# A change to a kernel

A Trainium2 kernel in raw Bass. Each change is traced through the code before it is run; then its result is given, and at the end why.

## The inputs

From the reference program:

~~~python
kernel_name = 'mk_hybrid_d1_jaxref_r8_64b8ea'
~~~

The reference program's inputs, by name, type and shape:

~~~text
L0_attn_a_embeddings: float32 [8, 512, 128]
L0_attn_a_W_Q: float32 [128, 128]
L0_attn_a_W_K: float32 [128, 128]
L0_attn_a_W_V: float32 [128, 128]
L0_attn_b_ln1_w: float32 [128]
L0_attn_b_ln1_b: float32 [128]
L0_attn_b_ln2_w: float32 [128]
L0_attn_b_ln2_b: float32 [128]
L0_attn_b_att_tmk: float32 [1, 1, 128]
L0_attn_b_att_tmv: float32 [1, 1, 128]
L0_attn_b_att_tmr: float32 [1, 1, 128]
L0_attn_b_time_decay: float32 [128]
L0_attn_b_time_first: float32 [128]
L0_attn_b_Wk: float32 [128, 128]
L0_attn_b_Wv: float32 [128, 128]
L0_attn_b_Wr: float32 [128, 128]
L0_attn_b_Wo: float32 [128, 128]
L0_attn_b_ffn_tmk: float32 [1, 1, 128]
L0_attn_b_ffn_tmr: float32 [1, 1, 128]
L0_attn_b_Wkey: float32 [512, 128]
L0_attn_b_Wrec: float32 [128, 128]
L0_attn_b_Wval: float32 [128, 512]
L0_ffn_Wg: float32 [128, 32]
L0_ffn_W1: float32 [32, 128, 64]
L0_ffn_W2: float32 [32, 64, 128]
L0_ffn_W3: float32 [32, 128, 64]
L0_ffn_Ws1: float32 [128, 128]
L0_ffn_Ws2: float32 [128, 128]
L0_ffn_Ws3: float32 [128, 128]
~~~

## The kernel

This version passes the check below. Parts that the changes do not touch are left out, as marked.

~~~python
from contextlib import ExitStack
import concourse.bass as bass
from concourse import mybir
ALU = mybir.AluOpType
ACT = mybir.ActivationFunctionType
AX_X = mybir.AxisListType.X
F32 = mybir.dt.float32
F32R = mybir.dt.float32r
BF16 = mybir.dt.bfloat16
P = 128
B = 8
S = 512
D = 128
T = S // P
E = 32
H = 64
TOP_K = 4
CAPACITY = 4 * (B * S * TOP_K) // E
PAIRS = E * H // P
UNITS = PAIRS + 1
GROUPS = 4
# ... lines 22 to 38 stand in the diff
MASKED = -1.0e30
NEVER = -1.0e38
BASE = 1
# ... lines 42 to 49 stand in the diff
            return ctx.enter_context(nc.sbuf_tensor(name, shape, dt))
        def bank(name, dt=F32):
            return ctx.enter_context(nc.psum_tensor(name, [P, 512], dt))
        def sem(name):
            return ctx.enter_context(nc.semaphore(name))
        def wide(ap):
            return ap.rearrange("p t d -> p (t d)")
# ... lines 57 to 59 left out
        vec = sb("vec", [P, 11])
        wg = sb("wg", [P, E])
        w1h = sb("w1h", [P, UNITS, P], F32R)
        w1l = sb("w1l", [P, UNITS, P], F32R)
        w3h = sb("w3h", [P, UNITS, P], F32R)
        w3l = sb("w3l", [P, UNITS, P], F32R)
        key_h = sb("key_h", [P, FB * P], F32R)
# ... lines 67 to 72 stand in the diff
        causal_b = sb("causal_b", [P, P], BF16)
        tri_b = sb("tri_b", [P, P], BF16)
        ones_b = sb("ones_b", [P, P], BF16)
        minus_half = sb("minus_half", [P, 2 * T])
# ... lines 77 to 84 left out
        a_v = sb("a_v", [P, T, D])
# ... lines 86 to 108 left out
        r_wT = sb("r_wT", [E, S])
        m_xh = sb("m_xh", [P, 2, S], F32R)
        m_xl = sb("m_xl", [P, 2, S], F32R)
        m_wb = sb("m_wb", [P, GRING * GP, S])
# ... lines 113 to 121 stand in the diff
        t_xk = sb("t_xk", [P, S])
        t_xv = sb("t_xv", [P, S])
        t_xr = sb("t_xr", [P, S])
        t_k = sb("t_k", [P, S])
        t_v = sb("t_v", [P, S])
        t_r = sb("t_r", [P, S])
# ... lines 128 to 148 stand in the diff
        t_st, t_mv = sb("t_st", [P, T, 6]), sb("t_mv", [P, T, 2])
        t_ve, t_rs = sb("t_ve", [P, 2 * T]), sb("t_rs", [P, 2 * T])
        pa = [bank("pa0"), bank("pa1")]
        pb = [bank("pb0"), bank("pb1")]
        py = bank("py")
        pq = bank("pq")
        pu, pv = bank("pu"), bank("pv")
        w_scratch = nc.dram_tensor("w_scratch", [2 * B, GROUPS, GP, 2, S], F32, kind="Internal").ap()
        names = (
            "in_x0 in_x1 in_xr in_am in_vec in_wg in_w1 in_w3 in_w2 in_mt in_key "
            "c_pool c_dve c_dec0 c_dec c_qkm_ps c_qkm "
            "a_stats a_mvs a_vedone a_rstd a_xn a_tr a_xT a_gps a_vps a_g a_v a_s a_mx a_nm a_exp a_pT a_pTs a_o a_ri a_add "
# ... lines 161 to 167 stand in the diff
            "out_done stats_seen"
        ).split()
        sig = {n: sem("s_" + n) for n in names}
        wb_first = [sem(f"s_wb_first{p}") for p in range(GP)]
        wb_in = [sem(f"s_wb_in{j}") for j in range(GROUPS)]
        def wait(eng, name, value):
            if not (isinstance(value, int) and value <= 0):
                eng.wait_ge(sig[name], value)
        def done(n):
            return n + BASE
# ... lines 178 to 180 left out
        def layer_of(q):
            return (0 if q < B else 1) if isinstance(q, int) else (0 if q.max_val < B else 1)
        def sequence(q):
            return q if layer_of(q) == 0 else q - B
        def sequence_before(g):
            if isinstance(g, int):
                return (g - 1) % B
# ... lines 188 to 195 stand in the diff
            eng.wait_ge(sig["m_h"], done(PAIRS * g + p + 1))
        def front(step):
            step(att=1, pro=0, lead=5)
        def is_late(g):
# ... lines 200 to 226 stand in the diff
            return pq if tmix is None and cmix is None else pv
        def router_bank(cmix):
            return pq if cmix is None else pv
        @block.sync
        def _(sp):
            sp.dma_start(chunk(0), xv[0]).then_inc(sig["in_x0"], 16)
            sp.dma_start(w_stage[:, 0:PAIRS, :], w1_in).then_inc(sig["in_w1"], 16)
            sp.dma_start(w_stage[:, PAIRS:2 * PAIRS, :], w3_in).then_inc(sig["in_w3"], 16)
# ... lines 235 to 240 stand in the diff
                sp.dma_start(chunk(c), xv[c]).then_inc(sig["in_xr"], 16)
            for name in ("m_v", "m_h", "m_y", "m_x"):
                sp.sem_inc(sig[name], BASE)
            def spread_weights(q):
                sp.wait_ge(sig["r_wT"], q + 1)
                sp.dma_start(w_scratch[q].rearrange("j a h s -> (j a h) s"), r_wT[:, :]).then_inc(sig["w_out"], 16)
                sp.wait_ge(sig["w_out"], 16 * q + 16)
                for j in range(GROUPS):
                    if j >= GRING:
                        sp.wait_ge(sig["m_h"], done(PAIRS * q + GP * (j - GRING + 1)))
                    elif isinstance(q, int) and q == 0:
                        sp.wait_ge(sig["c_wl"], 2)
                    else:
                        sp.wait_ge(sig["m_h"], done(PAIRS * (q - 1) + GP * (GROUPS - GRING + j + 1)))
                    at = GP * (j % GRING)
                    if isinstance(q, int) and q == 0 and j == 0:
                        for p in range(GP):
                            for h in range(2):
                                sp.dma_start(m_wb[H * h:H * (h + 1), p, :],
                                             w_scratch[q, j, p, h, :].partition_broadcast(H)).then_inc(wb_first[p], 16)
                        continue
                    for h in range(2):
                        sp.dma_start(m_wb[H * h:H * (h + 1), at:at + GP, :],
                                     w_scratch[q, j, :, h, :].partition_broadcast(H)).then_inc(wb_in[j], 16)
            def store(c):
                sp.wait_ge(sig["m_x"], done(B + c + 1))
                sp.dma_start(ov[c], chunk(c)).then_inc(sig["out_done"], 16)
# ... lines 268 to 275 left out
            sp.wait_ge(sig["out_done"], 16 * B)
        @block.gpsimd
        def _(pool):
# ... lines 279 to 292 left out
            def rsqrt(out, in_, ready, n, signal):
                pool.wait_ge(sig[ready], n)
                pool.tensor_tensor(out, in_, minus_half[:, 0:out.shape[1]], ALU.pow).then_inc(sig[signal], 1)
            def unit(g, p):
                if p == PAIRS:
                    return
                if isinstance(g, int) and g == 0 and p < GP:
                    pool.wait_ge(wb_first[p], 32)
# ... lines 301 to 308 stand in the diff
                pool.wait_ge(sig["c_wh"], loaded[1])
                pool.tensor_tensor(low[:, blocks, :], src, high[:, blocks, :].bitcast(F32),
                                   ALU.subtract).then_inc(sig["c_wl"], 1)
            def pro_step(q, slot):
                if slot == 2:
                    rsqrt(r_rs[:, :], r_ve[:, :], "r_vedone", q + 1, "r_rstd")
                if slot == 6:
                    pool.wait_ge(sig["r_xT"], q + 1)
                    pool.wait_ge(sig["m_xh"], q + 1)
                    pool.tensor_tensor(m_xl[:, q % 2, :], r_xT[:, :], m_xh[:, q % 2, :].bitcast(F32),
                                       ALU.subtract).then_inc(sig["m_xl"], 1)
            def time_step(m, slot):
                if slot == 0:
                    rsqrt(t_rs[:, :], t_ve[:, :], "t_ve", 2 * m + 2, "t_rstd")
                if slot == 4:
                    pool.wait_ge(sig["t_h"], m + 1)
                    pool.tensor_tensor(t_d[:, :], t_h[:, 1:1 + S], t_h[:, 0:S], ALU.subtract).then_inc(sig["t_d"], 1)
                if slot == 8:
# ... lines 327 to 333 stand in the diff
                    pool.wait_ge(sig["t_expb"], m + 1)
                    pool.tensor_tensor(t_n2[:, :], t_eb[:, 1, :], t_v[:, :], ALU.mult).then_inc(sig["t_n2"], 1)
            def channel_step(m, slot):
                if slot == 10:
                    pool.wait_ge(sig["t_u2"], m + 1)
                    pool.wait_ge(sig["t_u"], m + 1)
                    pool.tensor_tensor(wide(chunk(m)), wide(chunk(m)), wide(t_u2[:, :, :]), ALU.add)\
# ... lines 341 to 343 left out
                if slot == 6:
                    pool.wait_ge(sig["f_h"], m + 1)
                    pool.tensor_tensor(f_d[:, :], f_h[:, 1:1 + S], f_h[:, 0:S], ALU.subtract).then_inc(sig["f_d"], 1)
            def iteration(g=None, att=None, tmix=None, cmix=None, pro=None, lead=0):
                for slot in range(-lead, UNITS + 1):
# ... lines 349 to 356 stand in the diff
                        channel_step(cmix, slot)
                    if tmix is not None:
                        time_step(tmix, slot)
                    if pro is not None:
                        pro_step(pro, slot + lead)
            iteration(att=0)
            split_weights(slice(0, PAIRS), w1h, w1l, w_stage[:, 0:PAIRS, :], ("in_w1", 1))
            split_weights(slice(0, PAIRS), w3h, w3l, w_stage[:, PAIRS:2 * PAIRS, :], ("in_w3", 2))
            split_weights(slice(0, PAIRS), w2h, w2l, w2_stage, ("in_w2", 3))
            split_weights(slice(PAIRS, UNITS), w1h, w1l, mt[:, M_S1:M_S1 + 1, :], ("in_mt", 4))
            split_weights(slice(PAIRS, UNITS), w3h, w3l, mt[:, M_S3:M_S3 + 1, :], ("in_mt", 5))
            split_weights(slice(PAIRS, UNITS), w2h, w2l, mt[:, M_S2:M_S2 + 1, :], ("in_mt", 6))
            pool.wait_ge(sig["in_key"], 16)
            pool.wait_ge(sig["c_wh"], 7)
            pool.tensor_tensor(key_l[:, :], key_stage, key_h[:, :].bitcast(F32), ALU.subtract).then_inc(sig["c_wl"], 1)
# ... lines 372 to 378 left out
            iteration(B, tmix=3, cmix=2, pro=B + 1)
            for g in range(B + 1, 2 * B - 3):
                iteration(g, tmix=g - (B - 3), cmix=g - (B - 2), pro=g + 1)
            iteration(2 * B - 3, cmix=B - 1, pro=2 * B - 2)
# ... lines 383 to 389 stand in the diff
            act.dma_start(vec[:, :], vecs).then_inc(sig["in_vec"], 16)
            act.wait_ge(sig["in_vec"], 16)
            act.activation(decay[:, :], vec[:, DECAY:DECAY + 1], ACT.Exp).then_inc(sig["c_dec0"], 1)
            act.wait_ge(sig["c_qkm_ps"], 1)
            act.activation(qk_m[:, :], pv[:, 0:D], ACT.Copy).then_inc(sig["c_qkm"], 1)
            def unit(g, p, late):
                k = UNITS * g + p
                act.wait_ge(sig["m_a"], k + 1)
                if not (isinstance(k, int) and k < 2):
                    act.wait_ge(sig["m_v"], done(k) if p == 0 else done(k - 1))
                if p not in TANH_UNITS[late]:
                    ins = act.activation(m_th[:, p % 2, :], pa[p % 2][:, :], ACT.Silu)
                else:
                    ins = act.activation(m_th[:, p % 2, :], pa[p % 2][:, :], ACT.Tanh, scale=0.5)
                ins.then_inc(sig["m_th"], 1)
            def att_step(n, slot):
                if slot == 4:
                    act.wait_ge(sig["a_tr"], n + 1)
                    act.activation(a_xT[:, 0:S], pu[:, :], ACT.Copy).then_inc(sig["a_xT"], 1)
                if slot == 7:
                    act.wait_ge(sig["a_gps"], n + 1)
                    act.activation(a_g[:, :], pv[:, :], ACT.Copy).then_inc(sig["a_g"], 1)
                    act.wait_ge(sig["a_vps"], n + 1)
                    act.activation(wide(a_v[:, :, :]), pu[:, :], ACT.Copy).then_inc(sig["a_v"], 1)
# ... lines 414 to 424 left out
            def att_exp(n, i, tiles, at):
                act.wait_ge(sig["a_nm"], 3 * n + i + 1)
                wait(act, "a_pT", 3 * n + i)
                for t, o in zip(tiles, at):
                    ins = act.activation(a_p[:, o:o + P * (t + 1)], pv[:, o:o + P * (t + 1)], ACT.Exp,
                                         bias=a_nm[:, t:t + 1], scale=SCALE, accum_out=a_sum[:, t:t + 1])
                ins.then_inc(sig["a_exp"], 1)
            def turn_probs(n, i, blocks):
                act.wait_ge(sig["a_pT"], 3 * n + i + 1)
                act.activation(a_pT[:, 0:P * blocks], pu[:, 0:P * blocks], ACT.Copy).then_inc(sig["a_pTs"], 1)
            def pro_step(q, slot, cmix):
# ... lines 436 to 439 left out
                if slot == 7:
                    act.wait_ge(sig["r_tr"], q + 1)
                    act.activation(r_xT[:, :], router_bank(cmix)[:, :], ACT.Copy).then_inc(sig["r_xT"], 1)
                    act.activation(m_xh[:, q % 2, :], router_bank(cmix)[:, :], ACT.Copy).then_inc(sig["m_xh"], 1)
                if slot == 9:
                    act.wait_ge(sig["r_lg"], q + 1)
                    act.activation(wide(r_ex[:, :, :]), wide(r_lg[:, :, :]), ACT.Exp).then_inc(sig["r_ex"], 1)
                if slot == 14:
                    act.wait_ge(sig["r_wTps"], q + 1)
                    wait(act, "w_out", 16 * q)
                    act.activation(r_wT[:, :], pq[0:E, :], ACT.Copy).then_inc(sig["r_wT"], 1)
            def time_step(m, slot):
# ... lines 452 to 455 left out
                if slot == 4:
                    vectors_loaded()
                    wait(act, "t_u2", m)
                    normalise(t_u, chunk(m), t_rs[:, 0:T], t_nm[:, 0:T], "t_u")
                    act.wait_ge(sig["t_tr"], m + 1)
                    act.activation(t_h[:, 1:1 + S], pq[:, :], ACT.Identity, bias=vec[:, LN1_B:LN1_B + 1],
                                   scale=vec[:, LN1_W:LN1_W + 1]).then_inc(sig["t_h"], 1)
                if slot == 8:
                    act.wait_ge(sig["t_kps"], m + 1)
                    act.activation(t_k[:, :], pq[:, :], ACT.Copy).then_inc(sig["t_k"], 1)
                if slot == 9:
                    act.wait_ge(sig["t_vps"], m + 1)
                    act.activation(t_v[:, :], pq[:, :], ACT.Copy).then_inc(sig["t_v"], 1)
                if slot == 11:
                    act.wait_ge(sig["t_rps"], m + 1)
                    act.activation(t_r[:, :], pq[:, :], ACT.Tanh, scale=0.5).then_inc(sig["t_r"], 1)
                if slot == 10:
                    act.wait_ge(sig["t_a0"], m + 1)
                    act.wait_ge(sig["t_a1"], m + 1)
                    act.activation(wide(t_ea[:, :, :]), wide(t_ea[:, :, :]), ACT.Exp).then_inc(sig["t_expa"], 1)
                    act.wait_ge(sig["t_b0"], m + 1)
                    act.wait_ge(sig["t_b1"], m + 1)
                    act.activation(wide(t_eb[:, :, :]), wide(t_eb[:, :, :]), ACT.Exp).then_inc(sig["t_expb"], 1)
            def channel_step(m, slot):
                if slot == 8:
                    act.wait_ge(sig["f_xk"], 2 * m + 1)
                    act.activation(f_xh[:, :], f_xk[:, :], ACT.Copy).then_inc(sig["f_xh"], 1)
# ... lines 483 to 485 left out
                if slot == 7:
                    act.wait_ge(sig["f_tr"], m + 1)
                    act.activation(f_h[:, 1:1 + S], pu[:, :], ACT.Identity, bias=vec[:, LN2_B:LN2_B + 1],
                                   scale=vec[:, LN2_W:LN2_W + 1]).then_inc(sig["f_h"], 1)
                if slot == 10:
# ... lines 491 to 497 stand in the diff
                    relu_square(m, 2, pu)
                if slot == 15:
                    relu_square(m, 3, pv)
# ... lines 501 to 507 left out
            def normalise(dst, src, rs, nm, signal):
                for t in range(T):
                    ins = act.activation(dst[:, t, :], src[:, t, :], ACT.Identity, bias=nm[:, t:t + 1],
# ... lines 511 to 525 stand in the diff
                act.wait_ge(sig["m_y"], done(UNITS * g))
                act.activation(m_y[:, :], py[:, :], ACT.Copy).then_inc(sig["m_ys"], 1)
            def iteration(g=None, att=None, tmix=None, cmix=None, pro=None, late=False, lead=0):
                for slot in range(-lead, UNITS + 1):
                    if g is not None and slot < UNITS:
                        unit(g, slot, late)
                        split_high(*unit_before(g, slot, SPLIT_LAG))
                    if slot == 3:
                        out_copy(g)
                    if att is not None:
                        att_step(att, slot)
                    if cmix is not None:
                        channel_step(cmix, slot)
                    if pro is not None:
                        pro_step(pro, slot + lead, cmix)
                    if tmix is not None:
# ... lines 542 to 556 left out
            for p in range(UNITS - SPLIT_LAG, UNITS):
# ... lines 558 to 560 left out
        def _(pe):
# ... lines 562 to 564 left out
            def turn(ps, src, signal):
                for t in range(T):
                    ins = pe.transpose(ps[:, P * t:P * (t + 1)], src[:, t, :], ident[:, :])
                ins.then_inc(sig[signal], 1)
            def unit(g, p):
                k = UNITS * g + p
                if p == 0:
                    pe.wait_ge(sig["m_xl"], g + 1)
                    pe.wait_ge(sig["m_xh"], g + 1)
                lag = 1 if p == 0 else 2
                before = unit_before(g, p, lag)
                if by_tanh(*before):
                    wait(pe, "m_v", done(k + 1 - lag))
                else:
                    wait(pe, "m_th", k + 1 - lag)
                up(pa[p % 2], w1h, w1l, g, p).then_inc(sig["m_a"], 1)
                wait(pe, "m_v", done(k + 1 - lag))
                up(pb[p % 2], w3h, w3l, g, p).then_inc(sig["m_b"], 1)
            def up(ps, high, low, g, p):
                xh, xl = m_xh[:, g % 2, :], m_xl[:, g % 2, :]
                pe.matmul(ps[:, :], high[:, p, :], xh, start=True, stop=False)
                pe.matmul(ps[:, :], high[:, p, :], xl, start=False, stop=False)
                return pe.matmul(ps[:, :], low[:, p, :], xh, start=False, stop=True)
            def out_product(g, p):
# ... lines 589 to 597 stand in the diff
            def out_step(g, slot):
                if slot >= LAG:
                    out_product(g, slot - LAG)
                elif not (isinstance(g, int) and g == 0):
                    out_product(g - 1, UNITS - LAG + slot)
            def out_turn(g, ps, q=None):
                if g is None or (isinstance(g, int) and g == 0):
                    return
                pe.wait_ge(sig["m_ys"], g)
                if q is not None:
                    pe.wait_ge(sig["r_wT"], q)
                for t in range(T):
                    ins = pe.transpose(ps[:, P * t:P * (t + 1)], m_y[:, P * t:P * (t + 1)], ident[:, :])
                ins.then_inc(sig["m_yT"], 1)
            def att_step(n, slot, n_chunk, n_chunk_in_pv):
                if slot == 3:
                    pe.wait_ge(sig["a_xn"], n + 1)
                    turn(pu, a_xn, "a_tr")
                if slot == 6:
                    pe.wait_ge(sig["c_qkm"], 1)
                    pe.wait_ge(sig["a_xT"], n + 1)
                    if n_chunk is not None and n_chunk_in_pv:
                        pe.wait_ge(sig["m_x"], done(n_chunk))
                    pe.matmul(pv[:, :], qk_m[:, :], a_xT[:, 0:S], start=True, stop=True).then_inc(sig["a_gps"], 1)
                    for t in range(T):
                        ins = pe.matmul(pu[:, P * t:P * (t + 1)], a_xT[:, P * t:P * (t + 1)], am[:, 2, :],
# ... lines 624 to 628 left out
                if slot == 10:
                    pe.wait_ge(sig["a_v"], n + 1)
# ... lines 631 to 643 left out
            def scores(n, tiles, at):
                for t, o in zip(tiles, at):
# ... lines 646 to 650 left out
            def probs(n, i, blocks):
                pe.wait_ge(sig["a_exp"], 3 * n + i + 1)
                wait(pe, "a_add", 3 * n + i)
                for j in range(blocks):
                    ins = pe.transpose(pu[:, P * j:P * (j + 1)], a_p[:, P * j:P * (j + 1)], ident[:, :])
                ins.then_inc(sig["a_pT"], 1)
            def values(n, i, tiles, at):
                pe.wait_ge(sig["a_pTs"], 3 * n + i + 1)
                for t, o in zip(tiles, at):
# ... lines 660 to 663 left out
            def pro_step(q, slot, tmix, cmix):
                ps = router_bank(cmix)
                if slot == 6:
                    pe.wait_ge(sig["r_xn"], q + 1)
                    if cmix is not None:
                        pe.wait_ge(sig["m_x"], done(q - 1))
                    elif tmix is not None:
                        pe.wait_ge(sig["t_h"], tmix + 1)
                    elif not (isinstance(q, int) and q < 2):
                        pe.wait_ge(sig["m_x"], done(q - 1))
                    else:
                        wait(pe, "r_wT", q)
# ... lines 676 to 700 left out
            def time_step(m, slot, q, cmix):
                if slot == 4:
                    pe.wait_ge(sig["t_hn"], m + 1)
                    pe.wait_ge(sig["r_wT"], q)
                    wait(pe, "t_u2", m)
                    turn(pq, t_hn, "t_tr")
                if slot == 8:
                    pe.wait_ge(sig["t_xk"], 3 * m + 3)
                    if cmix is None:
                        pe.wait_ge(sig["r_lg"], q + 1)
                    pe.matmul(pq[:, :], mt[:, M_K, :], t_xk[:, :], start=True, stop=True).then_inc(sig["t_kps"], 1)
                if slot == 9:
                    pe.wait_ge(sig["t_k"], m + 1)
                    pe.matmul(pq[:, :], mt[:, M_V, :], t_xv[:, :], start=True, stop=True).then_inc(sig["t_vps"], 1)
                if slot == 10:
                    pe.wait_ge(sig["t_v"], m + 1)
                    pe.matmul(pq[:, :], mt[:, M_R, :], t_xr[:, :], start=True, stop=True).then_inc(sig["t_rps"], 1)
            def channel_step(m, slot, q):
# ... lines 719 to 740 left out
                if slot == 12:
                    pe.wait_ge(sig["f_tr2"], m + 1)
# ... lines 743 to 758 left out
            def iteration(g=None, att=None, tmix=None, cmix=None, pro=None, lead=0):
                for slot in range(-lead, UNITS):
# ... lines 761 to 765 left out
                    if att is not None:
                        att_step(att, slot, g, tmix is not None)
                    if cmix is not None:
                        channel_step(cmix, slot, cmix + B - 1)
                    if pro is not None:
                        pro_step(pro, slot + lead, tmix, cmix)
                    if tmix is not None:
# ... lines 773 to 791 left out
            for p in range(UNITS - LAG, UNITS):
# ... lines 793 to 795 left out
        def _(dve):
            for ap, value in ((r_p[:, :, E:E + TOP_K], -1.0), (r_carry[:, :], 0.0), (t_h[:, 0:1], 0.0),
                              (t_pp[:, 0:1], NEVER), (t_aa[:, 0:1], 0.0), (t_bb[:, 0:1], 0.0)):
# ... lines 799 to 812 left out
            def shifts(dst, mv, rs, signal):
                dve.scalar_tensor_tensor(out=dst, in0=mv[:, :, 0], scalar=-1.0, in1=rs, op0=ALU.mult,
                                         op1=ALU.mult).then_inc(sig[signal], 1)
            def normalise(dst, src, mv, rs, signal):
                for t in range(T):
                    ins = dve.tensor_scalar(dst[:, t, :], src[:, t, :], mv[:, t, 0:1], rs[:, t:t + 1],
                                            ALU.subtract, ALU.mult)
                ins.then_inc(sig[signal], 1)
            def unit(g, p, late):
                def wait_place():
# ... lines 823 to 833 stand in the diff
                if p not in TANH_UNITS[late]:
# ... lines 835 to 841 stand in the diff
                count = len(tanh) * (g - before) + tanh.index(p) + 1
                dve.scalar_tensor_tensor(out=m_th[:, r, :], in0=m_th[:, r, :], scalar=1.0, in1=pa[r][:, :],
                                         op0=ALU.add, op1=ALU.mult).then_inc(sig[through], 1)
                low()
# ... lines 846 to 852 stand in the diff
                    return
                c = sequence_before(g)
                dve.wait_ge(sig["m_yT"], g)
                dve.tensor_tensor(wide(chunk(c)), wide(chunk(c)), ps[:, :], ALU.add).then_inc(sig["m_x"], 1)
            def att_step(n, slot):
                if slot == 0:
                    if isinstance(n, int):
                        dve.wait_ge(sig["in_x0" if n == 0 else "in_x1"], 16)
                    row_stats(chunk(n), a_st, a_mv, n, "a_stats", "a_mvs")
                    dve.tensor_scalar(a_ve[:, 0:T], a_mv[:, :, 1], EPS, None, ALU.add).then_inc(sig["a_vedone"], 1)
# ... lines 863 to 865 left out
                if isinstance(n, int) and n == 0:
# ... lines 867 to 887 left out
            def high_part(i, loaded, shared):
                high = (w1h, w3h, w2h)[i]
                dve.wait_ge(sig[loaded], 16)
                if shared:
                    m = (M_S1, M_S3, M_S2)[i]
                    dve.tensor_copy(high[:, PAIRS, :], mt[:, m, :]).then_inc(sig["c_wh"], 1)
                else:
                    src = (w_stage[:, 0:PAIRS, :], w_stage[:, PAIRS:2 * PAIRS, :], w2_stage)[i]
                    dve.tensor_copy(high[:, 0:PAIRS, :], src).then_inc(sig["c_wh"], 1)
            def row_max(n, i, tiles, at):
                dve.wait_ge(sig["a_s"], 3 * n + i + 1)
                for t, o in zip(tiles, at):
# ... lines 900 to 903 left out
                dve.tensor_scalar(a_nm[:, a:b], a_mx[:, a:b], -SCALE, None, ALU.mult).then_inc(sig["a_nm"], 1)
            def add_att(n, i, tiles):
# ... lines 906 to 910 left out
                for t in tiles:
                    ins = dve.scalar_tensor_tensor(out=chunk(n)[:, t, :], in0=pu[:, P * t:P * (t + 1)],
# ... lines 913 to 915 left out
            def pro_step(q, slot, cmix):
                if slot == 2:
# ... lines 918 to 922 left out
                    dve.tensor_scalar(r_ve[:, :], r_mv[:, :, 1], EPS, None, ALU.add).then_inc(sig["r_vedone"], 1)
# ... lines 924 to 926 left out
                if slot == 8:
# ... lines 928 to 931 left out
                    dve.tensor_tensor(r_lg[:, :, :], lg, r_mx[:, :].unsqueeze(2).broadcast_to([P, T, E]),
                                      ALU.subtract).then_inc(sig["r_lg"], 1)
                if slot == 9:
                    dve.wait_ge(sig["r_ex"], q + 1)
                    dve.tensor_reduce(r_sum[:, :], r_ex[:, :, :], AX_X, ALU.add).then_inc(sig["r_sum"], 1)
# ... lines 937 to 939 left out
                    dve.scalar_tensor_tensor(out=r_p[:, :, 0:E], in0=r_ex[:, :, :], scalar=1.0,
                                             in1=r_ri[:, :].unsqueeze(2).broadcast_to([P, T, E]),
                                             op0=ALU.mult, op1=ALU.mult).then_inc(sig["r_p"], 1)
                if slot == 10:
# ... lines 944 to 958 left out
                    dve.tensor_tensor(r_ws[:, :, :], r_sel[:, :, :], r_p[:, :, 0:E], ALU.mult).then_inc(sig["r_ws"], 1)
                if slot == 12:
                    dve.wait_ge(sig["r_cnt"], q + 1)
                    wait(dve, "r_carry", q)
                    dve.tensor_tensor(r_pos[:, :, :], pq[:, 0:T * E].rearrange("p (t e) -> p t e", t=T),
                                      r_carry[:, :].unsqueeze(1).broadcast_to([P, T, E]), ALU.add).then_inc(sig["r_pos"], 1)
                    dve.wait_ge(sig["r_pos"], q + 1)
                    dve.wait_ge(sig["r_ws"], q + 1)
                    dve.scalar_tensor_tensor(out=wide(r_w[:, :, :]), in0=wide(r_pos[:, :, :]), scalar=float(CAPACITY),
                                             in1=wide(r_ws[:, :, :]), op0=ALU.is_le, op1=ALU.mult).then_inc(sig["r_w"], 1)
                    if isinstance(q, int) and q == B - 1:
                        dve.memset(r_carry[:, :], 0.0).then_inc(sig["r_carry"], 1)
                    else:
                        dve.tensor_tensor(r_carry[:, :], pq[:, T * E:(T + 1) * E], r_carry[:, :],
                                          ALU.add).then_inc(sig["r_carry"], 1)
            def time_step(m, slot):
                if slot == 0:
                    dve.wait_ge(sig["m_x"], done(m + 1))
                    row_stats(chunk(m), t_st, t_mv, m, "t_stats", "t_mvs")
                    dve.tensor_scalar(t_ve[:, 0:T], t_mv[:, :, 1], EPS, None, ALU.add).then_inc(sig["t_ve"], 1)
                    dve.tensor_scalar(t_ve[:, T:2 * T], t_mv[:, :, 1], 1.0 + EPS, EPS * EPS, ALU.mult,
                                      ALU.add).then_inc(sig["t_ve"], 1)
# ... lines 981 to 984 left out
                if slot == 6:
                    dve.wait_ge(sig["t_d"], m + 1)
                    for dst, c in ((t_xk, MIX_K), (t_xv, MIX_V), (t_xr, MIX_R)):
                        dve.scalar_tensor_tensor(out=dst[:, :], in0=t_d[:, :], scalar=vec[:, c:c + 1], in1=t_h[:, 0:S],
                                                 op0=ALU.mult, op1=ALU.add).then_inc(sig["t_xk"], 1)
                if slot == 9:
                    dve.wait_ge(sig["t_k"], m + 1)
                    dve.tensor_tensor_scan(out=t_pp[:, 1:1 + S], data0=decay[:, 0:1].to_broadcast([P, S]),
# ... lines 993 to 1005 stand in the diff
                                           op0=ALU.mult, op1=ALU.add).then_inc(sig["t_aa"], 1)
                    dve.tensor_tensor_scan(out=t_bb[:, 1:1 + S], data0=t_ea[:, 0, :], data1=t_ea[:, 1, :], initial=0.0,
                                           op0=ALU.mult, op1=ALU.add).then_inc(sig["t_bb"], 1)
                    dve.wait_ge(sig["t_expb"], m + 1)
                    dve.wait_ge(sig["t_aa"], m + 1)
                    dve.tensor_tensor(t_n1[:, :], t_eb[:, 0, :], t_aa[:, 0:S], ALU.mult).then_inc(sig["t_n1"], 1)
                    dve.wait_ge(sig["t_bb"], m + 1)
                    dve.tensor_tensor(t_d1[:, :], t_eb[:, 0, :], t_bb[:, 0:S], ALU.mult).then_inc(sig["t_d1"], 1)
                if slot == 12:
                    dve.wait_ge(sig["t_d1"], m + 1)
                    dve.tensor_tensor(t_d1[:, :], t_d1[:, :], t_eb[:, 1, :], ALU.add).then_inc(sig["t_den"], 1)
                    dve.wait_ge(sig["t_n2"], m + 1)
                    dve.wait_ge(sig["t_n1"], m + 1)
                    dve.tensor_tensor(t_n1[:, :], t_n1[:, :], t_n2[:, :], ALU.add).then_inc(sig["t_num"], 1)
# ... lines 1020 to 1027 left out
                if slot == 16:
                    dve.wait_ge(sig["t_ri"], T * m + T)
                    dve.wait_ge(sig["t_num"], m + 1)
                    dve.tensor_tensor(t_ri[:, :], t_n1[:, :], t_ri[:, :], ALU.mult).then_inc(sig["t_y"], 1)
                if slot == 17:
                    dve.wait_ge(sig["t_y"], m + 1)
                    dve.wait_ge(sig["t_r"], m + 1)
                    dve.scalar_tensor_tensor(out=t_n1[:, :], in0=t_r[:, :], scalar=1.0, in1=t_ri[:, :],
                                             op0=ALU.add, op1=ALU.mult).then_inc(sig["t_rw"], 1)
            def channel_step(m, slot):
                if slot == 8:
                    dve.wait_ge(sig["f_xh"], m + 1)
                    dve.tensor_tensor(f_xl[:, :], f_xk[:, :], f_xh[:, :].bitcast(F32), ALU.subtract).then_inc(sig["f_xl"], 1)
                if slot == 2:
                    if isinstance(m, int) and m == 0:
# ... lines 1043 to 1046 left out
                    dve.scalar_tensor_tensor(out=wide(t_u2[:, :, :]), in0=pq[:, :], scalar=0.5,
                                             in1=wide(t_u[:, :, :]), op0=ALU.mult, op1=ALU.add).then_inc(sig["t_u2"], 1)
                if slot == 3:
                    dve.wait_ge(sig["t_u2"], m + 1)
                    row_stats(t_u2, a_st, a_mv, m, "f_stats", "f_mvs")
                    dve.tensor_scalar(a_ve[:, 0:T], a_mv[:, :, 1], EPS, None, ALU.add).then_inc(sig["f_ve"], 1)
# ... lines 1053 to 1055 left out
                if slot == 7:
                    dve.wait_ge(sig["f_d"], m + 1)
                    for dst, c in ((f_xk, FMIX_K), (f_xr, FMIX_R)):
                        dve.scalar_tensor_tensor(out=dst[:, :], in0=f_d[:, :], scalar=vec[:, c:c + 1], in1=f_h[:, 0:S],
                                                 op0=ALU.mult, op1=ALU.add).then_inc(sig["f_xk"], 1)
# ... lines 1061 to 1067 stand in the diff
                    dve.scalar_tensor_tensor(out=wide(chunk(m)), in0=f_g, scalar=0.5, in1=wide(chunk(m)),
                                             op0=ALU.mult, op1=ALU.add).then_inc(sig["f_x"], 1)
            def invert(i):
                part = slice(P * i, P * (i + 1))
                dve.reciprocal(t_ri[:, part], t_d1[:, part]).then_inc(sig["t_ri"], 1)
            def iteration(g=None, att=None, tmix=None, cmix=None, pro=None, late=False, lead=0):
                for slot in range(-lead, UNITS + 1):
                    if g is not None and slot < UNITS:
# ... lines 1076 to 1078 left out
                    if att is not None:
                        att_step(att, slot)
                    if tmix is not None:
                        time_step(tmix, slot)
                    if pro is not None:
                        pro_step(pro, slot + lead, cmix)
                    if cmix is not None:
# ... lines 1086 to 1088 left out
            dve.tensor_scalar(decay[:, :], decay[:, :], -1.0, None, ALU.mult).then_inc(sig["c_dec"], 1)
# ... lines 1090 to 1100 left out
            for g in range(B + 1, 2 * B - 3):
                iteration(g, tmix=g - (B - 3), cmix=g - (B - 2), pro=g + 1, late=True)
            iteration(2 * B - 3, cmix=B - 1, pro=2 * B - 2, late=True)
            iteration(2 * B - 2, pro=2 * B - 1, late=True)
# ... lines 1105 to 1111 stand in the diff
    import concourse.bacc as _bacc
    from concourse.bass_utils import run_bass_kernel_spmd as _run
    def get(name):
        return np.asarray(inputs["L0_" + name])
# ... lines 1116 to 1119 left out
    arrays = {
# ... lines 1121 to 1131 left out
        "w1": np.ascontiguousarray(get("ffn_W1").transpose(1, 0, 2).reshape(D, PAIRS, P)),
        "w3": np.ascontiguousarray(get("ffn_W3").transpose(1, 0, 2).reshape(D, PAIRS, P)),
        "w2": np.ascontiguousarray(get("ffn_W2").reshape(PAIRS, P, D).transpose(1, 0, 2)),
# ... lines 1135 to 1141 left out
~~~

## The check

Each version is built for the chip and then run in the instruction-level simulator with its race detector on. The run must end, and the outputs must be finite and agree with the reference within bounds. A version can fail by a data race, a semaphore race, a deadlock, NaN or inf, wrong values, a read of memory that it has not written, or a refusal by the build. The simulator fills memory that was never written with NaN and refuses most reads of bytes that still belong to an earlier tile.

## Change 1, to the kernel above

~~~diff
--- before.py
+++ after.py
@@ -22,17 +22,15 @@
 GP = PAIRS // GROUPS
 GRING = 2
 LATE = B - 2
-PHASE_FROM = (0, LATE, 2 * B - 2)
 LAG = 4
 SPLIT_LAG = 2
-LOW_ON_POOL = (
-    (0, 4, 6, 7, 8, 9, 11, 12, 14, 15),
-    (6, 9, 12, 15),
-    (2, 9, 14),
-)
+NATIVE = range(B - 3, 2 * B - 3)
+NATIVE_UNITS = (1, 3, 5, 7, 9, 11, 13, 15)
+LOW_ON_POOL = ((0, 4, 6, 7, 8, 9, 11, 12, 14, 15), (0, 4, 8, 12), (6, 14), (6, 9, 12, 15), (2, 9, 14))
+POOL_FROM = (0, B - 3, B - 2, 2 * B - 3, 2 * B - 2)
+HIDDEN = 5
+HALVES = 3
 TANH_UNITS = {False: tuple(range(9, 14)), True: (10,)}
-HIDDEN_AT = (0, 1) * 7 + (0, 1, 2)
-SPLIT_AT = (0, 1, 2) * 3 + (0, 1, 2, 3) * 2
 FB = 4
 EPS = 1e-5
 SCALE = 1.0 / float(D) ** 0.5
@@ -42,8 +40,6 @@
 LN1_W, LN1_B, LN2_W, LN2_B, MIX_K, MIX_V, MIX_R, DECAY, FIRST, FMIX_K, FMIX_R = range(11)
 M_K, M_V, M_R, M_O, M_REC, M_S1, M_S3, M_S2, M_VAL = 0, 1, 2, 3, 4, 5, 6, 7, 8
 N_MATS = 12
-def since_last_use(places, p):
-    return next(n for n in range(1, len(places) + 1) if places[(p - n) % len(places)] == places[p])
 def hybrid_kernel(nc, x_in, att_mats, mats, key_in, vecs, w_gate, w1_in, w3_in, w2_in, x_out):
     with ExitStack() as ctx:
         def sb(name, shape, dt=F32):
@@ -67,6 +63,7 @@
         key_l = sb("key_l", [P, FB * P], F32R)
         w2h = sb("w2h", [P, UNITS, P], F32R)
         w2l = sb("w2l", [P, UNITS, P], F32R)
+        w2f = sb("w2f", [P, len(NATIVE_UNITS), P])
         qk_m = sb("qk_m", [P, D])
         ident = sb("ident", [P, P])
         ident_b = sb("ident_b", [P, P], BF16)
@@ -113,9 +110,9 @@
         w_stage = m_wb[:, :, :].rearrange("p a (b c) -> p (a b) c", c=P)
         m_th = sb("m_th", [P, 2, S])
         m_v = sb("m_v", [P, 2, S])
-        m_h = sb("m_h", [P, 3, S])
-        m_hh = sb("m_hh", [P, 4, S], F32R)
-        m_hl = sb("m_hl", [P, 4, S], F32R)
+        m_h = sb("m_h", [P, HIDDEN, S])
+        m_hh = sb("m_hh", [P, HALVES, S], F32R)
+        m_hl = sb("m_hl", [P, HALVES, S], F32R)
         m_y = sb("m_y", [P, S])
         t_u = sb("t_u", [P, T, D])
         t_h = sb("t_h", [P, 1 + S])
@@ -128,21 +125,20 @@
         t_pp = sb("t_pp", [P, 1 + S])
         t_aa = sb("t_aa", [P, 1 + S])
         t_bb = sb("t_bb", [P, 1 + S])
-        t_qq = sb("t_qq", [P, S])
         t_ea = sb("t_ea", [P, 2, S])
         t_eb = sb("t_eb", [P, 2, S])
         t_n1 = sb("t_n1", [P, S])
         t_ri = sb("t_ri", [P, S])
         t_u2 = sb("t_u2", [P, T, D])
         f_kk = sb("f_kk", [P, FB, S])
-        f_tr = sb("f_tr", [P, S])
         f_xh = sb("f_xh", [P, S], F32R)
         f_xl = sb("f_xl", [P, S], F32R)
-        t_ev, t_n2, t_d1, t_d = t_xk, t_xv, t_xr, t_n1
+        t_ev, t_n2, t_d1, t_d, t_qq = t_xk, t_xv, t_xr, t_n1, t_h[:, 1:1 + S]
         t_hn = t_ri[:, :].rearrange("p (t d) -> p t d", t=T)
         w2_stage = f_kk[:, :, :].rearrange("p a (b c) -> p (a b) c", c=P)
         f_hn, f_h, f_d, f_xk, f_xr = a_xn, a_xT, a_g, a_p, a_pT
         f_g = a_p[:, :]
+        f_tr = wide(a_v[:, :, :])
         r_xn, r_xT = t_k[:, :].rearrange("p (t d) -> p t d", t=T), t_v
         key_stage = t_k[:, :]
         r_nm, t_nm, f_nm = sb("r_nm", [P, T]), sb("t_nm", [P, 2 * T]), a_nm
@@ -161,7 +157,7 @@
             "r_stats r_mvs r_vedone r_rstd r_nm r_xn r_tr r_xT m_xh m_xl r_lgps r_mx r_lg r_ex r_sum r_ri r_p r_top r_pad r_rep "
             "r_sel r_ws r_cnt r_pos r_w r_carry r_wTps r_wT w_out "
             "c_wh c_wl m_a m_b m_th m_u m_u_late m_v m_h m_hh "
-            "m_hl_dve0 m_hl_pool0 m_hl_dve1 m_hl_pool1 m_hl_dve2 m_hl_pool2 m_y m_ys m_yT m_x "
+            "m_hl_dve m_hl_pool m_y m_ys m_yT m_x in_w2f "
             "t_stats t_mvs t_ve t_rstd t_nm t_hn t_tr t_h t_d t_xk t_kps t_vps t_rps t_k t_v t_r t_pp t_a0 t_a1 t_qq t_b0 t_b1 "
             "t_expa t_expb t_ev t_n2 t_aa t_bb t_n1 t_d1 t_den t_num t_ri t_y t_rw t_ops t_u t_u2 "
             "f_stats f_mvs f_ve f_rstd f_nm f_hn f_tr f_h f_d f_xk f_xh f_xl f_key f_rk f_kk f_rec f_zero f_tr2 f_kv f_g f_x "
@@ -188,8 +184,18 @@
             return sequence(g) - 1
         def unit_before(g, p, lag):
             return (g, p - lag) if p >= lag else (g - 1, UNITS + p - lag)
-        def gated(p):
-            return m_v[:, p % 2, :] if p < PAIRS else m_h[:, HIDDEN_AT[p], :]
+        def hidden(g, p):
+            return m_h[:, (UNITS * g + p) % HIDDEN, :]
+        def gated(g, p):
+            return m_v[:, p % 2, :] if p < PAIRS else hidden(g, p)
+        def native(g, p):
+            return g in NATIVE and p in NATIVE_UNITS
+        split_units = [k for k in range(2 * B * UNITS) if not native(*divmod(k, UNITS))]
+        def halves_at(g, p):
+            return split_units.index(UNITS * g + p) % HALVES
+        def halves_before(g, p):
+            i = split_units.index(UNITS * g + p) - HALVES
+            return split_units[i] if i >= 0 else None
         def wait_weighted(eng, g, p):
             if isinstance(g, int) and g < 0:
                 return
@@ -200,27 +206,31 @@
             return (g if isinstance(g, int) else g.max_val) >= LATE
         def by_tanh(g, p):
             return p in TANH_UNITS[is_late(g)]
-        def phase(g):
-            last = g if isinstance(g, int) else g.max_val
-            return sum(last >= first for first in PHASE_FROM[1:])
         def low_on_pool(g, p):
-            return p in LOW_ON_POOL[phase(g)]
-        def low_signal(g, p):
-            pool, i = low_on_pool(g, p), phase(g)
-            units = [u for u in range(UNITS) if low_on_pool(g, u) == pool]
-            return f"m_hl_{'pool' if pool else 'dve'}{i}", len(units) * (g - PHASE_FROM[i]) + units.index(p) + 1
+            return p in LOW_ON_POOL[sum(g >= first for first in POOL_FROM) - 1]
+        pool_lows = [k for k in split_units if low_on_pool(*divmod(k, UNITS))]
+        dve_lows = [k for k in split_units if not low_on_pool(*divmod(k, UNITS))]
         def wait_split(eng, g, p):
-            if isinstance(g, int) and g < 0:
+            if g < 0:
                 return
-            name, count = low_signal(g, p)
-            eng.wait_ge(sig[name], count)
-        def split_low(eng, g, p):
-            if isinstance(g, int) and g < 0:
+            k = UNITS * g + p
+            if low_on_pool(g, p):
+                eng.wait_ge(sig["m_hl_pool"], pool_lows.index(k) + 1)
+            else:
+                eng.wait_ge(sig["m_hl_dve"], dve_lows.index(k) + 1)
+        def wait_hidden(eng, g, p):
+            k = UNITS * g + p - HIDDEN
+            if k < 0:
                 return
-            at = SPLIT_AT[p]
-            eng.wait_ge(sig["m_hh"], UNITS * g + p + 1)
-            eng.tensor_tensor(m_hl[:, at, :], m_h[:, HIDDEN_AT[p], :], m_hh[:, at, :].bitcast(F32), ALU.subtract)\
-               .then_inc(sig[low_signal(g, p)[0]], 1)
+            if native(*divmod(k, UNITS)):
+                eng.wait_ge(sig["m_y"], done(k + 1))
+            else:
+                wait_split(eng, *divmod(k, UNITS))
+        def split_low(eng, g, p, signal):
+            at = halves_at(g, p)
+            eng.wait_ge(sig["m_hh"], split_units.index(UNITS * g + p) + 1)
+            eng.tensor_tensor(m_hl[:, at, :], hidden(g, p), m_hh[:, at, :].bitcast(F32), ALU.subtract)\
+               .then_inc(sig[signal], 1)
         def chunk(c):
             return x_sb[:, c, :, :]
         def out_bank(tmix, cmix):
@@ -235,6 +245,8 @@
             sp.dma_start(chunk(1), xv[1]).then_inc(sig["in_x1"], 16)
             sp.dma_start(wg[:, :], w_gate).then_inc(sig["in_wg"], 16)
             sp.dma_start(w2_stage, w2_in).then_inc(sig["in_w2"], 16)
+            for i, p in enumerate(NATIVE_UNITS):
+                sp.dma_start(w2f[:, i, :], w2_in[:, p, :]).then_inc(sig["in_w2f"], 16)
             sp.dma_start(mt[:, :, :], mats).then_inc(sig["in_mt"], 16)
             sp.dma_start(key_stage, key_in).then_inc(sig["in_key"], 16)
             for c in range(2, B):
@@ -301,8 +313,8 @@
                 elif p % GP == 0:
                     pool.wait_ge(wb_in[p // GP], 32 * g + 32 if p else 32 * g)
                 pool.wait_ge(sig["m_v"], done(UNITS * g + p + 1))
-                wait_split(pool, *unit_before(g, p, since_last_use(HIDDEN_AT, p)))
-                pool.tensor_tensor(m_h[:, HIDDEN_AT[p], :], gated(p), m_wb[:, p % (GRING * GP), :],
+                wait_hidden(pool, g, p)
+                pool.tensor_tensor(hidden(g, p), gated(g, p), m_wb[:, p % (GRING * GP), :],
                                    ALU.mult).then_inc(sig["m_h"], 1)
             def split_weights(blocks, high, low, src, loaded):
                 pool.wait_ge(sig[loaded[0]], 16)
@@ -327,7 +339,7 @@
                     pool.wait_ge(sig["t_pp"], m + 1)
                     pool.tensor_tensor(t_ea[:, 1, :], t_k[:, :], t_pp[:, 1:1 + S], ALU.subtract).then_inc(sig["t_a1"], 1)
                     pool.wait_ge(sig["t_qq"], m + 1)
-                    pool.tensor_tensor(t_eb[:, 0, :], t_pp[:, 0:S], t_qq[:, :], ALU.subtract).then_inc(sig["t_b0"], 1)
+                    pool.tensor_tensor(t_eb[:, 0, :], t_pp[:, 0:S], t_qq, ALU.subtract).then_inc(sig["t_b0"], 1)
                 if slot == 9:
                     pool.wait_ge(sig["t_expa"], m + 1)
                     pool.tensor_tensor(t_ev[:, :], t_ea[:, 1, :], t_v[:, :], ALU.mult).then_inc(sig["t_ev"], 1)
@@ -349,8 +361,8 @@
                     if g is not None and slot < UNITS:
                         unit(g, slot)
                         before = unit_before(g, slot, 1)
-                        if low_on_pool(*before):
-                            split_low(pool, *before)
+                        if UNITS * g + slot > 0 and not native(*before) and low_on_pool(*before):
+                            split_low(pool, *before, "m_hl_pool")
                     if att is not None and slot == 0:
                         rsqrt(a_rs[:, :], a_ve[:, :], "a_vedone", att + 1, "a_rstd")
                     if cmix is not None:
@@ -383,7 +395,7 @@
             iteration(2 * B - 2, pro=2 * B - 1)
             iteration(2 * B - 1)
             if low_on_pool(2 * B - 1, UNITS - 1):
-                split_low(pool, 2 * B - 1, UNITS - 1)
+                split_low(pool, 2 * B - 1, UNITS - 1, "m_hl_pool")
         @block.scalar
         def _(act):
             act.dma_start(am[:, :, :], att_mats).then_inc(sig["in_am"], 16)
@@ -491,7 +503,7 @@
                     relu_square(m, 0, pv)
                 if slot == 11:
                     act.wait_ge(sig["f_rec"], m + 1)
-                    act.activation(f_tr[:, :], pu[:, :], ACT.Tanh, scale=0.5).then_inc(sig["f_tr2"], 1)
+                    act.activation(f_tr, pu[:, :], ACT.Tanh, scale=0.5).then_inc(sig["f_tr2"], 1)
                 if slot == 12:
                     relu_square(m, 1, pv)
                 if slot == 14:
@@ -511,15 +523,17 @@
                                          scale=rs[:, t:t + 1])
                 ins.then_inc(sig[signal], 1)
             def split_high(g, p):
-                if isinstance(g, int) and g < 0:
+                if g < 0 or native(g, p):
                     return
                 k = UNITS * g + p
                 if p < PAIRS:
                     wait_weighted(act, g, p)
                 else:
                     act.wait_ge(sig["m_v"], done(k + 1))
-                wait(act, "m_y", done(k + 1 - since_last_use(SPLIT_AT, p)))
-                act.activation(m_hh[:, SPLIT_AT[p], :], m_h[:, HIDDEN_AT[p], :], ACT.Copy).then_inc(sig["m_hh"], 1)
+                held = halves_before(g, p)
+                if held is not None:
+                    act.wait_ge(sig["m_y"], done(held + 1))
+                act.activation(m_hh[:, halves_at(g, p), :], hidden(g, p), ACT.Copy).then_inc(sig["m_hh"], 1)
             def out_copy(g):
                 if g is None or (isinstance(g, int) and g == 0):
                     return
@@ -589,9 +603,15 @@
                 k = UNITS * g + p
                 if p == 0:
                     wait(pe, "m_ys", g)
-                pe.wait_ge(sig["m_hh"], k + 1)
+                if native(g, p):
+                    pe.wait_ge(sig["in_w2f"], 16 * len(NATIVE_UNITS))
+                    wait_weighted(pe, g, p)
+                    pe.matmul(py[:, :], w2f[:, NATIVE_UNITS.index(p), :], hidden(g, p), start=False, stop=False)\
+                      .then_inc(sig["m_y"], 1)
+                    return
+                pe.wait_ge(sig["m_hh"], split_units.index(k) + 1)
                 wait_split(pe, g, p)
-                hh, hl = m_hh[:, SPLIT_AT[p], :], m_hl[:, SPLIT_AT[p], :]
+                hh, hl = m_hh[:, halves_at(g, p), :], m_hl[:, halves_at(g, p), :]
                 pe.matmul(py[:, :], w2h[:, p, :], hh, start=(p == 0), stop=False)
                 pe.matmul(py[:, :], w2l[:, p, :], hh, start=False, stop=False)
                 pe.matmul(py[:, :], w2h[:, p, :], hl, start=False, stop=(p == UNITS - 1)).then_inc(sig["m_y"], 1)
@@ -823,11 +843,11 @@
                     if p < PAIRS:
                         wait_weighted(dve, *((g, p - 2) if p >= 2 else (g - 1, PAIRS - 2 + p)))
                     else:
-                        wait_split(dve, g - 1, p)
+                        wait_hidden(dve, g, p)
                 def low():
                     before = unit_before(g, p, SPLIT_LAG)
-                    if not low_on_pool(*before):
-                        split_low(dve, *before)
+                    if before[0] >= 0 and not native(*before) and not low_on_pool(*before):
+                        split_low(dve, *before, "m_hl_dve")
                 k = UNITS * g + p
                 r = p % 2
                 dve.wait_ge(sig["m_th"], k + 1)
@@ -835,7 +855,7 @@
                     low()
                     dve.wait_ge(sig["m_b"], k + 1)
                     wait_place()
-                    dve.tensor_tensor(gated(p), m_th[:, r, :], pb[r][:, :], ALU.mult).then_inc(sig["m_v"], 1)
+                    dve.tensor_tensor(gated(g, p), m_th[:, r, :], pb[r][:, :], ALU.mult).then_inc(sig["m_v"], 1)
                     return
                 tanh = TANH_UNITS[late]
                 through, before = ("m_u_late", LATE) if late else ("m_u", 0)
@@ -846,7 +866,7 @@
                 dve.wait_ge(sig["m_b"], k + 1)
                 dve.wait_ge(sig[through], count)
                 wait_place()
-                dve.scalar_tensor_tensor(out=gated(p), in0=m_th[:, r, :], scalar=0.5, in1=pb[r][:, :],
+                dve.scalar_tensor_tensor(out=gated(g, p), in0=m_th[:, r, :], scalar=0.5, in1=pb[r][:, :],
                                          op0=ALU.mult, op1=ALU.mult).then_inc(sig["m_v"], 1)
             def add_out(g, ps):
                 if g is None or (isinstance(g, int) and g == 0):
@@ -993,13 +1013,13 @@
                                            data1=t_k[:, :], initial=NEVER, op0=ALU.add, op1=ALU.max)\
                        .then_inc(sig["t_pp"], 1)
                     dve.wait_ge(sig["t_pp"], m + 1)
-                    dve.scalar_tensor_tensor(out=t_qq[:, :], in0=t_k[:, :], scalar=vec[:, FIRST:FIRST + 1],
+                    dve.scalar_tensor_tensor(out=t_qq, in0=t_k[:, :], scalar=vec[:, FIRST:FIRST + 1],
                                              in1=t_pp[:, 0:S], op0=ALU.add, op1=ALU.max).then_inc(sig["t_qq"], 1)
                     dve.scalar_tensor_tensor(out=t_ea[:, 0, :], in0=t_pp[:, 0:S], scalar=decay[:, 0:1],
                                              in1=t_pp[:, 1:1 + S], op0=ALU.add, op1=ALU.subtract).then_inc(sig["t_a0"], 1)
                     dve.wait_ge(sig["t_qq"], m + 1)
                     dve.scalar_tensor_tensor(out=t_eb[:, 1, :], in0=t_k[:, :], scalar=vec[:, FIRST:FIRST + 1],
-                                             in1=t_qq[:, :], op0=ALU.add, op1=ALU.subtract).then_inc(sig["t_b1"], 1)
+                                             in1=t_qq, op0=ALU.add, op1=ALU.subtract).then_inc(sig["t_b1"], 1)
                 if slot == 11:
                     dve.wait_ge(sig["t_ev"], m + 1)
                     dve.tensor_tensor_scan(out=t_aa[:, 1:1 + S], data0=t_ea[:, 0, :], data1=t_ev[:, :], initial=0.0,
@@ -1061,7 +1081,7 @@
                 if slot == 17:
                     dve.wait_ge(sig["f_tr2"], m + 1)
                     dve.wait_ge(sig["f_kv"], m + 1)
-                    dve.scalar_tensor_tensor(out=f_g, in0=f_tr[:, :], scalar=1.0, in1=pu[:, :],
+                    dve.scalar_tensor_tensor(out=f_g, in0=f_tr, scalar=1.0, in1=pu[:, :],
                                              op0=ALU.add, op1=ALU.mult).then_inc(sig["f_g"], 1)
                     dve.wait_ge(sig["f_g"], m + 1)
                     dve.wait_ge(sig["f_x"], 2 * m + 1)
@@ -1105,7 +1125,7 @@
             iteration(2 * B - 1, late=True)
             for p in range(UNITS - SPLIT_LAG, UNITS):
                 if not low_on_pool(2 * B - 1, p):
-                    split_low(dve, 2 * B - 1, p)
+                    split_low(dve, 2 * B - 1, p, "m_hl_dve")
             add_out(2 * B, pq)
 def kernel(**inputs):
     import numpy as np
~~~

### Trace

**Step 1. Diff in order.**
- Constants: `NATIVE` = g 5..12, `NATIVE_UNITS` = odd p 1..15, `HIDDEN=5`, `HALVES=3`. `POOL_FROM` = 0, 5, 6, 13, 14. `HIDDEN_AT`, `SPLIT_AT`, `PHASE_FROM`, `since_last_use` removed.
- New `w2f` [128, 8, 128] fp32. `m_h` 3→5, `m_hh` and `m_hl` 4→3.
- `t_qq` becomes `t_h[:, 1:1+S]`; `f_tr` becomes `wide(a_v)`.
- Semaphores: six `m_hl_*` become `m_hl_dve`, `m_hl_pool`; `in_w2f` added.
- Helpers: `hidden`, `gated(g, p)`, `native`, `split_units`, `halves_at`, `halves_before`, `wait_split`, `wait_hidden`, `split_low`.
- Sync: eight DMAs into `w2f`.
- Pool, ACT, PE, DVE: ring indices and waits changed; PE gains a native product; uses of `t_qq` and `f_tr` renamed.

**Step 2. Space and names.** `w2f` adds 4096 bytes per partition and `m_h` adds 4096. `t_qq` and `f_tr` free 2048 each, `m_hh` and `m_hl` free 2048 each. The sum is zero. Semaphores fall by three. `t_h` and `a_v` are allocated before their aliases. Left-out lines could use a removed helper, but no printed line does.

**Step 3. Are the list lookups legal?** `split_units.index(UNITS*g+p)` needs an integer and a non-native unit. Printed iteration loops are Python ranges; the loops in left-out lines are not visible. `split_high` returns for `g < 0 or native`. DVE `low()` tests `before[0] >= 0 and not native`. Pool tests `UNITS*g+slot > 0 and not native`. PE branches on `native` first, and `wait_hidden` calls `wait_split` only for split units. No lookup misses.

**Step 4. Low counters.** Unit k is lowered by Pool at slot k+1 or by DVE at slot k+2, each in increasing k. For k=0, `low_on_pool(0,0)` is true, so Pool gives count 1 and `pool_lows.index(0)+1` is 1. For g=5, Pool takes 0, 4, 8, 12, all even and split. For g=6..12 it takes 6 and 14. At g=15 it takes 2, 9, 14; the DVE tail issues 15 and 16, and the Pool tail condition is false. Each semaphore has one incrementing engine, so no foreign increment can meet a wait.

**Step 5. Hidden ring.** Unit k uses place k%5, last held by k-5. If k-5 was split, its readers are ACT (high) and the low subtraction. The low waits `m_hh`, so `wait_split` covers both. If k-5 was native, its reader is PE, and `m_y >= done(k-5+1)` covers it. First trip: k<5 returns. Middle: (6,6), k=108, previous 103 = (6,1), native, so the wait is `m_y >= 105`. Last: (15,16), k=271, previous 266 = (15,11), low on DVE. Unit 16 is written by DVE, which now calls `wait_hidden`; its place is next taken by (g+1,4) on Pool, which waits for the low of (g,16). No overwrite is unordered.

**Step 6. Halves ring.** `held` is three split units back. ACT waits `m_y >= done(held+1)`, incremented by the last of PE's three products, which read both hh and hl. Matmuls complete in program order by the Trainium skill's TensorE page, so that increment also covers the two earlier products. The low writes `m_hl` only after `m_hh`, so the reuse wait carries over. At a boundary, (5,0) is split index 85 and held is index 82, unit (4,14); (13,0) holds back to (12,12). Both are consistent.

**Step 7. Can the shorter ring deadlock?** The old places at p=13..16 and p=0 gave distance 4, and p=12 gave 13; now it is 3. ACT at slot k'+2 first waits `m_a >= k'+3`, from PE slot k'+2. PE's product k'-3 belongs to slot k'+1 (`LAG=4`), issued before that `m_a`. The call order inside the PE slot is left out, but slot k'+1 precedes slot k'+2 either way. Across iterations, (g-1,16) needs `m_y` of (g-1,13), which belongs to slot 0 of g, while ACT stands at slot 1. The dependency is already implied.

**Step 8. Can the hidden waits deadlock?** Pool first waits `m_v` of k, which needs `m_b` of k from PE slot k. Product k-5 belongs to PE slot k-1, issued earlier. DVE at p=16 waits `m_b` before `wait_place`, with the same implication. A split k-5 has its DVE low at slot k-3 or Pool low at slot k-4, both earlier on their queues. PE slot 4 waits `m_ys` from ACT slot 3; `split_high(g,1)` there needs at most `m_y` of (g-1,15), PE slot 2. No cycle.

**Step 9. Pool lows that move.** p=14 for g=6..12 makes Pool at slot 15 wait for ACT slot 16. The old set had p=15 there, making Pool at slot 16 wait for ACT slot 0 of the next iteration, a longer reach. No printed step needed by ACT slot 16 comes from Pool after slot 15.

**Step 10. End of run.** The tail high part of 15 needs `m_y` of 12, PE slot 16. The high part of 16 needs 13, the first tail product, whose DVE low is at slot 15. Both complete.

**Step 11. Native product.** `w2f[:, i, :]` is [128,128] fp32, `hidden` is [128,512] fp32, and the output is one 2 KiB bank. p=0 and p=16 are always split, so `start` at p=0 and `stop` at p=16 remain. Odd p uses `start=False`, adding onto the set bits. `enumerate(NATIVE_UNITS)` and `.index(p)` agree on the weight slice. The value is w2·h, what high and low parts sum to. PE waits `in_w2f >= 128`, all eight DMAs in full, and `m_h` for the hidden bytes. Each unit still increments `m_y` once, so `out_copy`'s `done(UNITS*g)` holds.

**Step 12. `t_qq` over `t_h`.** Earlier readers are Pool's `t_d` and DVE's three mixes. DVE waited `t_d` at slot 6. At slot 9 it waits `t_k`, which follows PE's wait on `t_xk >= 3m+3`, so the mixes have completed. Column 0 keeps its zero. Pool (`t_b0`) and DVE (`t_b1`) read `t_qq`. Does the next `t_h` write by ACT wait for them? ACT waits `t_b0` and `t_b1` at slot 10, before slot 4 of the next chunk. Closed.

**Step 13. `f_tr` over `a_v`.** The `f_*` buffers already alias `a_xn`, `a_xT`, `a_g`, `a_p`, `a_pT`, so attention and channel work cannot share an iteration. The last attention's reader of `a_v` is PE. ACT writes `f_tr` after `f_rec`, a later PE matmul in order. DVE reads it at slot 17; the write-again dependency is that of the old buffer. Dtype and size match. Whether `a_v` has another alias is in left-out lines.

**Step 14. Weighing.** No fault was found. The riskiest new access is PE's direct read of `m_h` against the write five units on; `eng.wait_ge(sig["m_y"], done(k + 1))` in `wait_hidden` closes it. The remaining doubt lies in unseen loops and slot order. The forecast is a pass.

Verdict before the run: it passes the check (chance of passing: 87 in 100).

### Result

The version failed with a data race.

~~~text
RaceCondition: Single-core race (core 0)
WRITE(t_v) without proper synchronization with prior op READ(t_v) which is Pool instruction #185, but this WRITE is only synchronized with Pool instructions through #184.
Prior Instruction I-820 :  PL TensorTensor wait:S[s_m_xh]>=7 out=[dt.float32r@m_xl_set:[[1024, 128], [1, 512]]] in=[dt.float32@t_v_set:[[512, 128], [1, 512]], dt.float32@m_xh_set:[[1024, 128], [1, 512]]] op=AluOpType.subtract  update:S[s_m_xl]++1
Current Instruction I-2453 : ACT Activation wait:S[s_t_vps]>=1 out=[dt.float32@t_v_set:[[512, 128], [1, 512]]] in=[dt.float32@pq_set:[[512, 128], [1, 512]], 0, 1, 0] func=ActivationFunctionType.Copy  update:S[s_t_v]++1
~~~

## Trying a fix

The ACT instruction writes `t_v` for chunk 0 behind `s_t_vps>=1`. Pool #185, which waits `s_m_xh>=7`, is the `m_xl` subtraction of q=6 and reads `r_xT`, an alias of `t_v`. The numbers fit g=5. Pool runs `unit(5, 6)` and then, in slot 6, that subtraction. ACT writes `t_v` in slot 9. Before the change, `split_high(5, 7)` at ACT slot 9 waited for the `m_h` of unit (5,7), which Pool issues after the subtraction. Now `if g < 0 or native(g, p):` returns there, so ACT's newest such wait covers (5,6), likely #184. PE takes `m_xl` only at the next iteration's unit 0. All eight time chunks share the slip. ACT needs the `m_xl` count itself: q is m+6, so the count is m+7, or `m + B - 1`. The wait belongs at the only printed `t_v` write that shares an iteration with that read.

~~~diff
--- before.py
+++ after.py
@@ -477,4 +477,5 @@
                     act.activation(t_k[:, :], pq[:, :], ACT.Copy).then_inc(sig["t_k"], 1)
                 if slot == 9:
+                    act.wait_ge(sig["m_xl"], m + B - 1)
                     act.wait_ge(sig["t_vps"], m + 1)
                     act.activation(t_v[:, :], pq[:, :], ACT.Copy).then_inc(sig["t_v"], 1)
~~~

The new wait orders each `t_v` write after the Pool read of the same iteration, from m=0 with count 7 to m=7 with count 14. Pool needs only ACT's slot 7 for that subtraction, so ACT slot 9 cannot close a cycle. Pool alone increments `m_xl`, in order, and no space is added. The remaining risk is another ordering that rested on the removed `m_h` or `m_hh` waits, perhaps in left-out lines. Chance of passing: 80 in 100.

The patched version passed the check.

The run confirms the wait on `m_xl`, which cures the fault and keeps the whole change; the patched version was not run on a chip. It holds the `t_v` write, and the ACT instructions queued behind it, until that subtraction ends. The claim that all eight chunks share the slip rests for chunks 1 and 2 on left-out iteration calls; the message shows chunk 0, and the printed calls show chunks 3 to 7. The try calls this "the only printed `t_v` write that shares an iteration with that read". ACT's slot 7 copy into `r_xT` is another write of those bytes, but it comes before the read and feeds it.

## Why change 1 failed

The rule, from the message and the code: an overwrite must be ordered, directly or through other waits, after every earlier read of the bytes by another engine, under whichever name they were read. Before the change that cover was indirect, the `m_h` wait in `split_high`, which reached past Pool's subtraction only because Pool issues its unit 7 after it. A chip could be harmed: engines synchronise only through semaphores by the Trainium skill's architecture page, so a late Pool would read the new `t_v` into `m_xl`.

The trace in hindsight. Step 3 quoted "`split_high` returns for `g < 0 or native`" and used it only to prove that list lookups are legal. It never listed the waits lost with the return for odd units of g = 5 to 12, among them the one that mattered, `wait_weighted(act, g, p)`. Steps 12 and 13 examined the two newly aliased buffers, and step 13 named the older `f_*` aliases, but neither looked at the older alias of `t_v`. Step 14's forecast of a pass was therefore wrong. The printed `r_xn, r_xT = t_k[:, :].rearrange("p (t d) -> p t d", t=T), t_v`, with Pool's slot 6 read and ACT's slot 9 write, would have shown the gap once unit 7's wait was struck out.

Step 7 also miscounted: the old distance 4 held for p = 1 and p = 2 as well as p = 13 to 16 and p = 0. Its "now it is 3" counts split units: where native units lie between, the distance is up to 6 units, and inside the native iterations (g-1,16) needs the `m_y` of (g-1,10), not of (g-1,13). Neither slip affected the verdict, since the products needed there are earlier ones.

To carry over. When a change makes some loop trips skip a helper, list each wait that those trips lose. Then check every buffer, aliased or not, in which two conflicting accesses were ordered only through such a wait, directly or along a chain of waits, even if neither access was edited.
